# A change to a kernel

A Trainium2 kernel in raw Bass. Each change is traced through the code before it is run; then its result is given, and at the end why.

## The kernel

This version passes the check below. Parts that the changes do not touch are left out, as marked.

~~~python
import numpy as np
import concourse.bass as bass
from concourse import mybir
from contextlib import ExitStack
F32, BF16, I32, U16 = mybir.dt.float32, mybir.dt.bfloat16, mybir.dt.int32, mybir.dt.uint16
ALU = mybir.AluOpType
ACT = mybir.ActivationFunctionType
AX = mybir.AxisListType
LANES = 128
TILES_U = 4
UNIT = LANES * TILES_U
UNITS_P = 2
# ... lines 13 to 17 left out
WINDOW = LANES
BANK = 512
NODE_P = 112
NODE_G = 4
GROUP = NODE_G * NODE_P
H_TILES = 4
H_GROUP = H_TILES * LANES
H_AHEAD = 2
# ... lines 26 to 29 left out
H_LAND = 23
H_ONE = 8
# ... lines 32 to 36 left out
CHUNK = 112
BUCKETS = 112
SIZES = [112, 112, 112, 112, 80, 80, 56, 40, 40, 40]
TILES_R = [5, 5, 5, 5, 4, 4, 3, 2, 2, 2]
LOOPED = 4
PACED = 5
TOGETHER = {5: 1, 4: 2, 3: 2, 2: 4, 1: 4}
CAP_T = 5
CAP = CAP_T * LANES
SPACE = CAP + LANES
FILLED = 384
# ... lines 48 to 54 stand in the diff
SLOT_T = 8
TAIL_MORE = 7
LOADS_AT = 1
# ... lines 58 to 62 left out
class Count:
    def __init__(self, base, per_iter=0, i=None):
        self.base, self.per_iter, self.i = base, per_iter, i
    def value(self, times=1, plus=0):
        fixed = self.base * times + plus
        return fixed if self.i is None else self.i * (self.per_iter * times) + fixed
    def over(self, ways):
        return Count(self.base // ways, self.per_iter // ways, self.i)
def wait_for(eng, sem, at, times=1, plus=0):
    v = at.value(times, plus)
    if at.i is None and v <= 0:
        return
    eng.wait_ge(sem, v)
def build(nc, n_nodes, n_edges, n_real, F, R, t):
    n_units = n_edges // UNIT
    n_pairs = n_units // UNITS_P
    n_tiles = n_edges // LANES
    rounds = len(SIZES)
# ... lines 81 to 89 left out
    n_h = -(-n_nodes // H_GROUP)
# ... lines 91 to 98 left out
    PREPS = 12
# ... lines 100 to 103 left out
    mid_step = CHUNK // 2
    first_item, first_sum = [0], [0]
    items_of = {}
    for r in range(rounds):
        some = TOGETHER[TILES_R[r]]
# ... lines 109 to 124 left out
    with ctx:
        def sb(name, shape, dt=F32, stack=ctx):
            return stack.enter_context(nc.sbuf_tensor(name, shape, dt))
        def ps(name, shape, dt=F32):
            return ctx.enter_context(nc.psum_tensor(name, shape, dt))
        def sem(name):
            return ctx.enter_context(nc.semaphore(name))
        ident = sb("ident", [LANES, LANES])
        ident_bf = sb("ident_bf", [LANES, LANES], BF16)
        before = sb("before", [LANES, LANES], BF16)
# ... lines 135 to 138 left out
        iota = sb("iota", [LANES, NODE_P])
# ... lines 140 to 145 left out
        w_f2 = sb("w_f2", [F, F])
# ... lines 147 to 149 left out
        bias_w = sb("bias_w", [F, 1])
# ... lines 151 to 160 left out
        win_limit = sb("win_limit", [1, n_pairs])
# ... lines 162 to 175 left out
        counts = sb("counts", [1, rounds + 1, BUCKETS])
        attr = sb("attr", [LANES, 2, PAIR])
        ends = sb("ends", [LANES, 2, PAIR], U16)
        win = sb("win", [LANES, 2, PARTS * F], BF16)
# ... lines 180 to 186 stand in the diff
        place_max = sb("place_max", [LANES, RING, TILES_U])
        start_at = sb("start_at", [LANES, RING, TILES_U])
        onehot = sb("onehot", [LANES, RING, TILES_U, BUCKETS], BF16)
        product = sb("product", [LANES, TILES_U, BUCKETS], BF16)
        pair_hot = sb("pair_hot", [LANES, 2, BUCKETS], BF16)
        unit_hot = sb("unit_hot", [LANES, RING, BUCKETS], BF16)
        stats = sb("stats", [LANES, 2, H_TILES, 6])
        mean_var = sb("mean_var", [LANES, n_h * H_TILES, 2])
        rstd = sb("rstd", [LANES, n_h * H_TILES])
        shift = sb("shift", [LANES, n_h * H_TILES])
        with ExitStack() as ahead_only:
            x_all = sb("x_all", [LANES, n_h * H_TILES, F], F32, ahead_only)
            hn = sb("hn", [LANES, 2, H_TILES, F], F32, ahead_only)
            hT = sb("hT", [F, 2, H_TILES, LANES], F32, ahead_only)
            h_rest = sb("h_rest", [LANES, H_TILES, F], F32, ahead_only)
            h_parts = sb("h_parts", [LANES, H_DEEP, H_TILES, PARTS, F], BF16, ahead_only)
        agg = sb("agg", [F, rows_l, NODE_P])
        seg = sb("seg", [LANES, SEGS, SLOT_T, ROW])
        seg_hot = sb("seg_hot", [LANES, SEGS, SLOT_T, NODE_P])
# ... lines 206 to 224 stand in the diff
        s_src, s_dst, s_weight = sem("s_src"), sem("s_dst"), sem("s_weight")
        s_weights = sem("s_weights")
# ... lines 227 to 239 left out
        s_prep = sem("s_prep")
# ... lines 241 to 251 left out
        s_hn, s_hT, s_hTs, s_hm, s_h0, s_hr, s_h1, s_h2 = (
            sem(n) for n in ("s_hn", "s_hT", "s_hTs", "s_hm", "s_h0", "s_hr", "s_h1", "s_h2"))
# ... lines 254 to 257 left out
        s_scat = [sem(f"s_scat{k}") for k in range(RING)]
        s_segld = [sem(f"s_segld{k}") for k in range(SEGS)]
        s_z, s_gelu, s_smu, s_w, s_pick, s_ph, s_hg, s_prod, s_turn, s_msg, s_key = (
            sem(n) for n in ("s_z", "s_gelu", "s_smu", "s_w", "s_pick", "s_ph", "s_hg", "s_prod", "s_turn", "s_msg", "s_key"))
        s_hot, s_pair, s_units, s_rank, s_place, s_idx, s_total, s_count = (
            sem(n) for n in ("s_hot", "s_pair", "s_units", "s_rank", "s_place", "s_idx", "s_total", "s_count"))
        s_seghot, s_seg, s_agg = sem("s_seghot"), sem("s_seg"), sem("s_agg")
        g_ld, g_win, g_z, g_gelu, g_smu, g_w, g_ph, g_hg, g_msg, g_keyed, g_hot, g_seg, g_agg, g_clear = (
            sem(n) for n in ("g_ld", "g_win", "g_z", "g_gelu", "g_smu", "g_w", "g_ph", "g_hg", "g_msg", "g_keyed", "g_hot",
                             "g_seg", "g_agg", "g_clear"))
# ... lines 268 to 278 left out
        bucket_rows = [sorted_rows[b * buf_rows:(b + 1) * buf_rows, :].rearrange("(l a) f -> l a f", a=SPACE) for b in range(BUFS)]
        lots = [(0, spray), (spray, full_lanes)]
# ... lines 281 to 296 stand in the diff
            return g if st.i is None and st.rnd == 0 and H_AHEAD <= g < n_h else None
        def prep_at(st):
            k = st.c - (PREP_FIRST if st.rnd == 0 else 0)
            return k if st.i is None and 0 <= k < PREPS and st.rnd + 1 < chunks else None
        class Item:
            def __init__(self, rnd, j, i=None, per=0):
                self.rnd, self.tiles, self.some = rnd, TILES_R[rnd], TOGETHER[TILES_R[rnd]]
                self.x = Count(first_item[rnd] + j, per, i)
                self.slot = (first_item[rnd] + j) % SEGS
                self.bucket = j * self.some if i is None else i * per + j
# ... lines 307 to 313 stand in the diff
            def __init__(self, rnd, i, c):
                self.rnd, self.i, self.c = rnd, i, c
            def first(self, back):
                return starts[self.rnd] + self.c - back
            def has(self, back=0):
                return self.i is not None or 0 <= self.first(back) < n_units
            def at(self, back=0):
                return Count(self.first(back), BODY if self.i is not None else 0, self.i)
            def pair(self, back=0):
                return Count(self.first(back) // 2, BODY // 2 if self.i is not None else 0, self.i)
            def rnd_of(self, back=0):
                return self.rnd if self.first(back) >= starts[self.rnd] or self.i is not None else self.rnd - 1
            def opens(self, back=0):
                return self.i is None and self.has(back) and self.first(back) in starts
            def chunk(self, back=0):
                return self.first(back) // CHUNK if self.i is None and self.has(back) and self.first(back) % CHUNK == 0 else None
            def q(self, back=0):
                return (self.c - back) // 2 % 2
            def v(self, back=0):
# ... lines 333 to 338 stand in the diff
                return [Item(self.rnd - 1, self.c - SEG_LAG - back, self.i, BODY)] if self.rnd > 0 else []
            def group(self, back=0):
                g = self.first(back) - n_units - SEG_LAG
                return g if self.i is None and 0 <= g < n_groups else None
        def beats(eng, step, tail=True):
            for rnd in range(rounds):
# ... lines 345 to 350 left out
            for c in range(SEG_LAG + n_groups + TAIL_MORE if tail else 2):
                step(Beat(rounds, None, c))
        def stored(slot, units):
            return sum(min(TILES_U, max(0, real_tiles - n * TILES_U)) for n in range(slot, units, RING))
# ... lines 355 to 361 left out
        def _(sp):
# ... lines 363 to 374 left out
            def load_ends(p, q):
                if p.i is None and 2 * p.base % CHUNK == 0:
                    sp.wait_ge(s_e16[2 * p.base // CHUNK], 16)
# ... lines 378 to 395 left out
            sp.dma_start(w_f2[:, :], t["w_f2T"]).then_inc(s_w_f2, 16)
            sp.dma_start(bias_w[:, :], t["biases"][0, 0, :].unsqueeze(1)).then_inc(s_w_f2, 16)
# ... lines 398 to 408 left out
            def load_pair(p, q):
# ... lines 410 to 421 left out
                sp.dma_start(win[:, q, :], h3[bass.ds(first, WINDOW), :]).then_inc(s_win[q], 16)
            def load_buckets(it):
                if it.x.i is None and it.x.base == first_item[it.rnd]:
                    for k in range(RING):
                        sp.wait_ge(s_scat[k], 16 * stored(k, starts[it.rnd + 1]))
                    for b in range(H_DEEP):
                        sp.wait_ge(s_hst[b], 16 * ((n_h + H_DEEP - 1 - b) // H_DEEP))
                wait_for(sp, s_seg, it.x, 1, 1 - SEGS)
                sp.sem_inc(s_carry, 1)
                rows = bucket_rows[it.rnd % BUFS][bass.ds(it.bucket, it.some), 0:it.tiles * LANES, :]
                sp.dma_start(seg[:, it.slot, 0:it.some * it.tiles, :].rearrange("p (l n) f -> p l (n f)", l=it.some),
                             rows.rearrange("l (p n) f -> p l (n f)", n=it.tiles)).then_inc(s_segld[it.slot], 16)
            def step(st):
# ... lines 435 to 440 left out
                if st.i is None and st.rnd == chunks and st.c == 0:
                    sp.wait_ge(s_prep, PREPS * chunks)
# ... lines 443 to 464 left out
            def everywhere():
                sp.wait_ge(s_z, n_units)
                sp.wait_ge(s_ph, n_units)
# ... lines 468 to 477 left out
        def _(pool):
# ... lines 479 to 483 left out
            pool.iota(lane[:, :], pattern=[[0, 1]], base=0, channel_multiplier=1,
                      allow_small_or_imprecise_dtypes=True)
            pool.iota(iota[:, :], pattern=[[1, NODE_P]], base=0, channel_multiplier=0,
# ... lines 487 to 493 stand in the diff
            pool.memset(ident[:, :], 0.0)
            pool.memset(ident_bf[:, :], 0.0).then_inc(s_pool, 1)
            pool.wait_ge(s_pool, 2)
            for m in (ident, ident_bf):
                pool.affine_select(out=m[:, :], in_=m[:, :], compare_op=ALU.not_equal, fill=1.0, base=0,
                                   pattern=[[-1, LANES]], channel_multiplier=1).then_inc(s_pool, 1)
            pool.affine_select(out=before[:, :], in_=before[:, :], compare_op=ALU.is_gt, fill=0.0, base=0,
                               pattern=[[1, LANES]], channel_multiplier=-1).then_inc(s_pool2, 1)
            pool.affine_select(out=not_before[:, :], in_=not_before[:, :], compare_op=ALU.is_ge, fill=0.0, base=0,
                               pattern=[[-1, LANES]], channel_multiplier=1).then_inc(s_pool2, 1)
            def scatter(n, slot, tiles=TILES_U):
# ... lines 505 to 507 left out
                if n.i is not None or FREE <= n.base <= n_units - 3:
                    wait_for(pool, s_w, n, 1, 3)
                elif n.base >= FREE:
                    pool.wait_ge(s_w, n_units)
                pool.sem_inc(s_go, 1)
                for k in range(tiles):
                    pool.indirect_dma_start(out=sorted_rows[:, :],
                                            out_offset=bass.IndirectOffsetOnAxis(ap=row_idx[:, slot, k:k + 1], axis=0),
                                            in_=msg[:, slot, k, :], in_offset=None).then_inc(s_scat[slot], 16)
            def step(st):
                if st.opens(2) and st.has(2):
                    if 0 < st.rnd_of(2) < BUFS:
                        pool.wait_ge(s_zero[st.rnd_of(2)], 16 * BUCKETS)
                    if st.rnd_of(2) >= BUFS:
                        pool.wait_ge(s_seg, first_item[st.rnd_of(2) - BUFS + 1])
# ... lines 523 to 527 left out
            def add_bias(g, turn):
                deep, times = g % DEEP, turn * (n_groups // DEEP) + g // DEEP + 1
                pool.wait_ge(s_xl[deep], 48 * times)
                pool.tensor_tensor(x_out[:, deep, :, :], x_out[:, deep, :, :], bias_o2[:, :].unsqueeze(1).to_broadcast([NODE_P, NODE_G, F]),
                                   ALU.add).then_inc(s_xb, 1)
# ... lines 533 to 535 left out
            def everywhere():
                rows = seg[:, :, :, :].rearrange("p a b c -> p (a b c)").bitcast(BF16)[:, 0:TILES_U * PARTS * F].rearrange(
                    "p (k f) -> p k f", k=TILES_U)
                pool.wait_ge(s_seg, first_item[rounds])
# ... lines 540 to 550 left out
        def _(act):
# ... lines 552 to 554 left out
            def cast_round(r):
# ... lines 556 to 558 left out
                act.copy(dst_u[:, :], dst_i[:, :]).then_inc(s_cast, 1)
# ... lines 560 to 563 left out
            def deviations(lo, hi):
                act.wait_ge(s_ag, hi)
                cols = slice(lo * H_TILES, hi * H_TILES)
                act.activation(rstd[:, cols], mean_var[:, cols, 1], ACT.Sqrt, bias=eps[:, :]).then_inc(s_sqrt, 1)
            def normalize(g):
                act.wait_ge(s_shift, min(g, H_AHEAD) + 1)
                if g >= 2:
                    act.wait_ge(s_hT, g - 1)
                for k in range(H_TILES):
                    last = act.activation(hn[:, g % 2, k, :], x_all[:, g * H_TILES + k, :], ACT.Relu,
                                          bias=shift[:, g * H_TILES + k:g * H_TILES + k + 1],
                                          scale=rstd[:, g * H_TILES + k:g * H_TILES + k + 1])
                last.then_inc(s_hn, 1)
            def transposed(g):
# ... lines 578 to 584 stand in the diff
                    act.wait_ge(s_hst[g % H_DEEP], 16 * (g // H_DEEP))
                act.copy(h_parts[:, g % H_DEEP, :, 0, :], h_bank(g)[:, :, :]).then_inc(s_h0, 1)
            def second_part(g):
                act.wait_ge(s_hr, g + 1)
                act.copy(h_parts[:, g % H_DEEP, :, 1, :], h_rest[:, :, :]).then_inc(s_h1, 1)
            def store_h(g):
                act.wait_ge(s_h2, g + 1)
                act.dma_start(h3_view[:, g * H_TILES:(g + 1) * H_TILES, :],
                              h_parts[:, g % H_DEEP, :, :, :].rearrange("p n s f -> p n (s f)")).then_inc(s_hst[g % H_DEEP], 16)
            def fill(b, bucket):
                rows = sorted_rows[bass.ds(b * buf_rows + bucket * SPACE + FILLED, fill_rows), :]
# ... lines 596 to 604 left out
            deviations(1, H_AHEAD)
            normalize(1)
            first_part(0)
            second_part(0)
# ... lines 609 to 615 left out
            def keys(n, slot, rnd):
                wait_for(act, s_scat[slot], n.over(RING), 16 * TILES_U)
                act.activation(msg[:, slot, :, F], node_p[:, bass.ds(n.value(TILES_U), TILES_U)], ACT.Copy,
# ... lines 619 to 625 stand in the diff
                wait_for(act, s_scat[slot], n.over(RING), 16 * TILES_U)
                for k in range(TILES_U):
                    last = act.activation(msg[:, slot, k, 0:F], p_m[:, k, :], ACT.Copy, scale=weight[:, bass.ds(n.value(TILES_U, k), 1)])
                last.then_inc(s_msg, 1)
            def limits(n, slot, rnd):
                wait_for(act, s_idx, n, 1, 1 - RING)
                tiles = bass.ds(n.value(TILES_U), TILES_U)
                act.activation(place_max[:, slot, :], node_l[:, tiles], ACT.Identity, scale=float(SPACE), bias=last_row[:, rnd:rnd + 1])
                act.activation(start_at[:, slot, :], earlier[:, tiles], ACT.Copy).then_inc(s_limit, 1)
            def step(st):
                if st.rnd == 0 and st.i is None and st.c == 0:
                    gelu_of(st.at(), st.v())
                    act.wait_ge(s_last, 1)
                    act.wait_ge(s_prep, PREPS - 1)
# ... lines 640 to 646 stand in the diff
                    for k in range(4):
                        fill(0, k)
                    return
                if st.rnd == 0 and st.i is None and st.c == CHECK_FROM + 2:
                    act.wait_ge(s_prep, PREPS)
                    load_round(1)
                if st.has(0):
                    gelu_of(st.at(), st.v())
                if st.i is None and st.rnd == 0 and st.c == H_SQRT:
                    deviations(H_AHEAD, n_h)
                if h_at(st, 0) is not None:
# ... lines 658 to 667 stand in the diff
                    load_round(st.rnd + 1)
                if prep_at(st) == 6:
# ... lines 670 to 672 left out
                if st.has(0) and st.rnd == 0:
                    n = st.c if st.i is None else st.i * BODY + st.c
                    b = 1 if st.i is not None or st.c >= mid_step else 0
                    for k in range(2):
# ... lines 677 to 691 stand in the diff
                    limits(st.at(), st.ring(), st.rnd)
                if st.rnd == 0 and st.i is None and st.c == H_STATS:
                    first_part(1)
                if st.rnd == 0 and st.i is None and st.c == H_STATS + 1:
                    second_part(1)
# ... lines 697 to 700 left out
            def hidden_out(g, turn):
                b, n = g % 2, turn * n_groups + g
# ... lines 703 to 705 left out
                inner = p_u[b][:, :, :].rearrange("p a n -> p (a n)")[:, 0:GROUP]
                act.activation(hid_gelu[:, b, :], inner, ACT.Gelu, scale=SMU_S, bias=bias_gelu[:, :])
                act.activation(hid_lin[:, b, :], inner, ACT.Identity, scale=SMU_L, bias=bias_lin[:, :]).then_inc(s_oe, 1)
# ... lines 709 to 734 left out
        def _(dve):
# ... lines 736 to 740 left out
            def node_stats(g):
                dve.wait_ge(s_x[chunk_of[g]], 32 if x_chunks[chunk_of[g]][1] * H_TILES > h_full else 16)
# ... lines 743 to 761 left out
            def rest_of_h(g):
                dve.wait_ge(s_h0, g + 1)
                if g >= 1:
                    dve.wait_ge(s_h2, g)
                dve.tensor_tensor(h_rest[:, :, :], h_bank(g)[:, :, :],
                                  h_parts[:, g % H_DEEP, :, 0, :], ALU.subtract).then_inc(s_hr, 1)
            def third_part(g):
                dve.wait_ge(s_h1, g + 1)
                dve.tensor_tensor(h_parts[:, g % H_DEEP, :, 2, :], h_rest[:, :, :], h_parts[:, g % H_DEEP, :, 1, :], ALU.subtract).then_inc(s_h2, 1)
            def prepare(r, k):
# ... lines 772 to 776 left out
                dve.wait_ge(s_prep, PREPS * r + k)
# ... lines 778 to 808 left out
                last.then_inc(s_prep, 1)
# ... lines 810 to 824 left out
            dve.tensor_scalar(w_f2[:, :], w_f2[:, :], SMU_W, None, ALU.mult).then_inc(s_scaled, 1)
            rest_of_h(0)
            dve.wait_ge(s_pool, 4)
            dve.tensor_copy(p_iota[:, 0:NODE_P], iota[:, :]).then_inc(s_iota, 1)
# ... lines 829 to 832 left out
            dve.tensor_scalar(win_row[:, :], win_i[:, :], lane[:, :], None, ALU.add).then_inc(s_win_row, 1)
# ... lines 834 to 843 left out
            def set_limits():
# ... lines 845 to 847 left out
                dve.tensor_scalar(w_o2[:, :], w_o2[:, :], SMU_W, None, ALU.mult).then_inc(s_scaled_out, 1)
# ... lines 849 to 855 left out
            def smu(n, v):
                wait_for(dve, s_gelu, n, 1, 1)
                wait_for(dve, s_w, n, 1, -1)
                dve.scalar_tensor_tensor(act1[:, v, :], p_z[:, :], SMU_L, gelu[:, v, :], ALU.mult, ALU.add).then_inc(s_smu, 1)
# ... lines 860 to 863 left out
            def bucket_of(n, slot):
                wait_for(dve, s_rank, n, 1, 2 - RING)
                dve.tensor_tensor(onehot[:, slot, :, :], p_iota[:, 0:BUCKETS].unsqueeze(1).to_broadcast([LANES, TILES_U, BUCKETS]),
                                  node_l[:, bass.ds(n.value(TILES_U), TILES_U)].unsqueeze(2).to_broadcast([LANES, TILES_U, BUCKETS]),
                                  ALU.is_equal).then_inc(s_hot, 1)
            def units_of(n, slot):
                wait_for(dve, s_hot, n, 1, 1)
                dve.tensor_tensor(pair_hot[:, :, :], onehot[:, slot, 0:2, :], onehot[:, slot, 2:4, :], ALU.add).then_inc(s_pair, 1)
# ... lines 872 to 881 stand in the diff
                wait_for(dve, s_idx, n, 1, -1)
                wait_for(dve, s_limit, n, 1, 1)
                for k in range(TILES_U):
                    last = dve.tensor_tensor_reduce(out=product[:, k, :], in0=onehot[:, slot, k, :], in1=p_pos[:, 0:BUCKETS],
                                                    scale=1.0, scalar=start_at[:, slot, k:k + 1], op0=ALU.mult, op1=ALU.add,
                                                    accum_out=place[:, v, k:k + 1])
                if half:
                    last = dve.scalar_tensor_tensor(counts[:, rounds, :], p_pos[0:1, 0:BUCKETS], float(CAP - FILLED), seed_row[:, 0, :],
                                                    ALU.add, ALU.subtract)
                last.then_inc(s_place, 1)
            def row_numbers(n, v, slot):
                wait_for(dve, s_place, n, 1, 1)
                wait_for(dve, s_scat[slot], n.over(RING), 16 * TILES_U)
                dve.tensor_tensor(row_idx[:, slot, :], place[:, v, :], place_max[:, slot, :], ALU.min).then_inc(s_idx, 1)
            def totals(rnd):
# ... lines 897 to 899 left out
                else:
                    dve.scalar_tensor_tensor(counts[:, rnd, :], p_pos[0:1, 0:BUCKETS],
                                             float((CAP + FILLED) // 2 + (CAP - FILLED) // 2 - LANES * TILES_R[rnd]),
                                             seed_row[:, rnd % BUFS, :], ALU.add, ALU.subtract).then_inc(s_count, 1)
            def bucket_hot(it):
                wait_for(dve, s_segld[it.slot], it.x.over(SEGS), 16, 16)
                wait_for(dve, s_seg, it.x, 1, 1 - SEGS)
                n = it.some * it.tiles
                dve.scalar_tensor_tensor(seg_hot[:, it.slot, 0:n, :], seg[:, it.slot, 0:n, F:F + 1].to_broadcast([LANES, n, NODE_P]),
                                         -float(LANES * (it.rnd + 1)),
                                         p_iota[:, 0:NODE_P].unsqueeze(1).to_broadcast([LANES, n, NODE_P]), ALU.add, ALU.is_equal
                                         ).then_inc(s_seghot, 1)
            def gather_sum(it):
# ... lines 913 to 919 stand in the diff
                    dve.tensor_tensor(rows, rows, new, ALU.add).then_inc(s_agg, 1)
            def step(st):
                if st.has() and st.v() == 0:
                    wait_for(dve, s_ends[st.q()], st.pair().over(2), 16, 16)
                for it in st.items():
                    bucket_hot(it)
                if st.rnd == 0 and st.i is None and st.c == 0:
                    dve.wait_ge(s_prep, 4)
                    smu(st.at(), st.v())
                    bucket_of(st.at(), st.ring())
                    units_of(st.at(), st.ring())
                    pick_target(st.at(), st.pair(), st.q(), st.v())
                    rest_of_first()
                    return
# ... lines 934 to 945 stand in the diff
                    smu(st.at(), st.v())
                    pick_target(st.at(), st.pair(), st.q(), st.v())
                    bucket_of(st.at(), st.ring())
# ... lines 949 to 962 stand in the diff
                    third_part(1)
                if st.rnd == 0 and st.i is None and st.c == CHECK_FROM:
                    dve.wait_ge(s_low, 1)
                    prepare(0, PREPS - 1)
# ... lines 967 to 973 left out
                    node_moments(stats_at(st, 1))
                if st.i is None and st.rnd == 0 and st.c == H_SQRT + 1:
# ... lines 976 to 985 stand in the diff
                    check()
                if st.group(3) is not None:
# ... lines 988 to 990 left out
            def check():
                most = (CAP - FILLED) / 2
                dve.wait_ge(s_count, rounds)
# ... lines 994 to 997 left out
                dve.tensor_reduce(reach[:, 3:4], counts[:, rounds, :], axis=AX.X, op=ALU.max, apply_absolute_value=True)
                link(dve.tensor_reduce(reach[:, 4:5], counts[:, BUFS:rounds, :].rearrange("p r l -> p (r l)"), axis=AX.X, op=ALU.max))
                dve.tensor_scalar(reach[:, 0:1], reach[:, 0:1], most, None, ALU.add)
                link(dve.tensor_scalar(reach[:, 1:2], reach[:, 1:2], most + 0.5 - WINDOW / 2, None, ALU.add))
                link(dve.tensor_reduce(reach[:, 5:6], reach[:, 0:5], axis=AX.X, op=ALU.max))
                dve.tensor_scalar(general[:, :], reach[:, 5:6], most + 0.5, None, ALU.is_gt).then_inc(s_flag, 1)
            def smu_out(g, turn):
# ... lines 1005 to 1008 left out
                dve.tensor_tensor(hid[:, b, :], hid_gelu[:, b, :], hid_lin[:, b, :], ALU.add).then_inc(s_os, 1)
            def output(g, turn):
# ... lines 1011 to 1013 left out
                dve.tensor_tensor(x_out[:, deep, :, :], p_out[b][0:NODE_P, :].rearrange("p (k n) -> p k n", k=NODE_G),
                                  x_out[:, deep, :, :], ALU.add).then_inc(s_of, 1)
            beats(dve, step)
            def everywhere():
                dve.memset(agg[:, :, :], 0.0).then_inc(g_clear, 1)
                dve.wait_ge(g_clear, 1)
                with dve.Fori(0, n_units) as u:
                    dve.wait_ge(g_gelu, u + 1)
                    dve.scalar_tensor_tensor(act1[:, 0, :], p_z[:, :], SMU_L, gelu[:, 0, :], ALU.mult, ALU.add).then_inc(g_smu, 1)
                    dve.tensor_scalar(g_p1[:, :], node_p[:, bass.ds(u * TILES_U, TILES_U)], 1.0, None, ALU.add)
                    dve.wait_ge(g_w, u + 1)
                    dve.wait_ge(g_hg, u + 1)
                    dve.tensor_tensor(msg[:, 0, :, 0:F], p_m[:, :, :], hg[:, 0, :, :], ALU.mult).then_inc(g_msg, 1)
                    dve.wait_ge(g_msg, u + 1)
                    for l in range(BUCKETS):
                        dve.scalar_tensor_tensor(g_key[:, l % 2, :], node_l[:, bass.ds(u * TILES_U, TILES_U)], float(l), g_p1[:, :],
                                                 ALU.is_equal, ALU.mult).then_inc(g_keyed, 1)
                        dve.wait_ge(g_keyed, u * BUCKETS + (l + 1))
                        dve.scalar_tensor_tensor(seg_hot[:, 0, 0:TILES_U, :],
                                                 g_key[:, l % 2, :].unsqueeze(2).to_broadcast([LANES, TILES_U, NODE_P]), -1.0,
# ... lines 1034 to 1040 stand in the diff
                    if g >= 1:
                        output(g - 1, 1)
            if_general(dve, everywhere)
        @block.tensor
        def _(pe):
            pe.wait_ge(s_pool, 4)
# ... lines 1047 to 1060 stand in the diff
            transpose_nodes(0)
            pe.wait_ge(s_w_in, 16)
            first_layer(0)
            pe.wait_ge(s_attr_ones, 1)
            pe.wait_ge(s_w_f1, 32)
            def filter1(n, p, q, v):
                if v == 0:
                    wait_for(pe, s_attr[q], p.over(2), 16, 16)
                wait_for(pe, s_smu, n)
# ... lines 1070 to 1082 stand in the diff
                    wait_for(pe, s_win[q], p.over(2), 16, 16)
                wait_for(pe, s_pick, n, 1, 1)
                wait_for(pe, s_hg, n)
                for part in range(PARTS):
                    last = pe.matmul(p_h[:, :, :].rearrange("f k e -> f (k e)"), win[:, q, part * F:(part + 1) * F], pick[:, v, :],
                                     start=(part == 0), stop=(part == PARTS - 1))
                last.then_inc(s_ph, 1)
            def counted(slot, rnd):
                return pe.matmul(p_pos[:, 0:BUCKETS], not_before[:, :], unit_hot[:, slot, :], start=False, stop=False,
                                 skip_group_check=True)
            def rank(n, slot, rnd, opens):
                wait_for(pe, s_units, n, 1, 1)
                wait_for(pe, s_place, n)
                if opens:
                    if rnd > 0:
                        counted((slot - 1) % RING, rnd - 1).then_inc(s_total, 1)
# ... lines 1099 to 1101 left out
                else:
                    counted((slot - 1) % RING, rnd)
                pe.matmul(p_pos[:, 0:BUCKETS], before[:, :], unit_hot[:, slot, :], start=False, stop=False,
                          skip_group_check=True).then_inc(s_rank, 1)
# ... lines 1106 to 1115 stand in the diff
                last.then_inc(s_seg, 1)
            def hidden(g, turn):
                b, n = g % 2, turn * n_groups + g
                if turn == 0:
                    pe.wait_ge(s_agg, first_sum[rounds - 1] + g + 1)
                if n > 1:
                    pe.wait_ge(s_oe, n - 1)
                pe.matmul(p_u[b][:, :, :].rearrange("p a n -> p (a n)")[:, 0:GROUP], w_o1[:, :],
                          agg[:, g * NODE_G:(g + 1) * NODE_G, :], start=True, stop=True).then_inc(s_u, 1)
            def last_layer(g, turn):
                b, n = g % 2, turn * n_groups + g
# ... lines 1127 to 1133 left out
            def step(st):
                if st.rnd == 0 and st.i is None and st.c == 1:
# ... lines 1136 to 1139 left out
                    rank(st.at(1), st.ring(1), st.rnd_of(1), st.opens(1))
                    targets(st.at(1), st.pair(1), st.q(1), st.v(1))
                    filter1(st.at(), st.pair(), st.q(), st.v())
                    transpose_nodes(1)
                    return
                if st.rnd == rounds - 1 and st.c == 0:
                    pe.wait_ge(s_ld, 16 * N_LD)
# ... lines 1147 to 1166 stand in the diff
                if st.group(2) is not None:
                    hidden(st.group(2), 0)
# ... lines 1169 to 1171 left out
            def everywhere():
# ... lines 1173 to 1175 left out
                with pe.Fori(0, n_units) as u:
# ... lines 1177 to 1179 left out
                    for k in range(TILES_U):
                        for part in range(PARTS):
                            last = pe.matmul(p_h[:, k, :], ident_bf[:, :], rows[:, k, part * F:(part + 1) * F],
# ... lines 1183 to 1185 left out
                    for k in range(TILES_U):
                        pe.matmul(p_m[:, k, :], ident[:, :], bias_f2[:, :], start=(k == 0), stop=False)
                    for k in range(TILES_U):
                        last = pe.matmul(p_m[:, k, :], act1[:, 0, k * LANES:(k + 1) * LANES], w_f2[:, :],
                                         start=False, stop=(k == TILES_U - 1))
                    last.then_inc(g_w, 1)
# ... lines 1192 to 1198 stand in the diff
                for g in range(n_groups + 1):
                    if g < n_groups:
# ... lines 1201 to 1204 left out
def kernel(**inputs):
# ... lines 1206 to 1208 left out
    n_nodes, F = x.shape
# ... lines 1210 to 1216 left out
    def col(a):
# ... lines 1218 to 1246 left out
~~~

## The check

Each version is built for the chip and then run in the instruction-level simulator with its race detector on. The run must end, and the outputs must be finite and agree with the reference within bounds. A version can fail by a data race, a semaphore race, a deadlock, NaN or inf, wrong values, a read of memory that it has not written, or a refusal by the build. The simulator fills memory that was never written with NaN and refuses most reads of bytes that still belong to an earlier tile.

## Change 1, to the kernel above

~~~diff
--- before.py
+++ after.py
@@ -48,7 +48,9 @@
 BUFS = 3
 SEG_LAG = 8
 PEEL = 3
-PEEL_FIRST = 22
+PEEL_FIRST = 28
+SWITCH = 24
+H_EVERY = 3
 PREP_FIRST = 60
 RING = 4
 SEGS = 4
@@ -180,7 +182,7 @@
         gelu = sb("gelu", [F, 2, UNIT])
         act1 = sb("act1", [F, 2, UNIT])
         pick = sb("pick", [LANES, 2, UNIT], BF16)
-        hg = sb("hg", [LANES, 2, TILES_U, F])
+        hg = sb("hg", [LANES, RING, TILES_U, F])
         msg = sb("msg", [LANES, RING, TILES_U, ROW])
         row_idx = sb("row_idx", [LANES, RING, TILES_U], I32)
         place = sb("place", [LANES, 2, TILES_U])
@@ -206,19 +208,20 @@
         x_out = sb("x_out", [NODE_P, DEEP, NODE_G, F])
         hid_gelu = gelu[:, :, 0:GROUP]
         hid = act1[:, :, 0:GROUP]
-        hid_lin = hg[:, :, :, :].rearrange("p b k f -> p b (k f)")[:, :, 0:GROUP]
+        hid_lin = hg[:, 0:2, :, :].rearrange("p b k f -> p b (k f)")[:, :, 0:GROUP]
         g_dst = sb("g_dst", [LANES, TILES_U], I32)
         g_p1 = sb("g_p1", [LANES, TILES_U])
         g_key = sb("g_key", [LANES, 2, TILES_U])
         p_z = ps("p_z", [LANES, BANK])
-        p_w = ps("p_w", [F, TILES_U, LANES])
+        p_w = [ps(f"p_w{v}", [F, TILES_U, LANES]) for v in range(2)]
         p_h = ps("p_h", [F, TILES_U, LANES])
         p_m = ps("p_m", [LANES, TILES_U, F])
-        p_u = [p_w, p_h]
+        p_u = [p_w[0], p_h]
         p_pos = ps("p_pos", [LANES, BANK])
         p_iota = ps("p_iota", [LANES, BANK])
         p_out = [p_z, p_pos]
-        p_seg = [ps(f"p_seg{v}", [LANES, BANK]) for v in range(2)]
+        p_seg = ps("p_seg", [LANES, BANK])
+        p_sums = [p_seg, p_w[1][:, :, :].rearrange("p k n -> p (k n)")]
         s_x = [sem(f"s_x{k}") for k in range(len(x_chunks))]
         s_xpad = sem("s_xpad")
         s_ld = sem("s_ld")
@@ -281,16 +284,16 @@
         last_groups = last_rows // NODE_G
         assert last_groups * NODE_G == last_rows
         def h_bank(g):
-            return p_seg[1][:, :].rearrange("p (k n) -> p k n", k=H_TILES)
+            return p_seg[:, :].rearrange("p (k n) -> p k n", k=H_TILES)
         def peel(rnd):
             return PEEL_FIRST if rnd == 0 else PEEL if rnd < LOOPED else SIZES[rnd] // BODY
         def h_ready(p):
-            return 1 if p < H_ONE else min(n_h, H_AHEAD + max(0, p - H_LAND))
+            return 1 if p < H_ONE else min(n_h, H_AHEAD + max(0, p - H_LAND) // 2)
         def h_at(st, lag):
             at = st.c - H_FROM - lag
-            if st.i is not None or st.rnd > 0 or at < 0 or at % 2:
+            if st.i is not None or st.rnd > 0 or at < 0 or at % H_EVERY:
                 return None
-            g = H_AHEAD + at // 2
+            g = H_AHEAD + at // H_EVERY
             return g if g < n_h else None
         def stats_at(st, lag):
             g = H_AHEAD + st.c - H_STATS - lag
@@ -307,7 +310,8 @@
                 pair = self.some == 1
                 self.opens, self.closes = not pair or j % 2 == 0, not pair or j % 2 == 1
                 self.n = Count(first_sum[rnd] + (j // 2 if pair else j), per // 2, i)
-                self.bank = (first_sum[rnd] + (j // 2 if pair else j)) % 2
+                self.last = rnd == rounds - 1
+                self.bank = j % 2 if self.last else 0
                 self.col = j % 2 * NODE_P if pair else 0
                 self.wide = 2 if pair else self.some
         class Beat:
@@ -333,6 +337,10 @@
                 return (self.c - back) % 2
             def ring(self, back=0):
                 return (self.c - back) % RING
+            def behind(self, early):
+                if self.rnd == 0 and self.i is None and self.c <= SWITCH:
+                    return early if self.c < SWITCH else None
+                return early + 1
             def items(self, back=0):
                 if self.i is None:
                     return [Item(r, j) for r, j in items_of.get(self.first(back), ())]
@@ -487,7 +495,7 @@
                       allow_small_or_imprecise_dtypes=True)
             pool.iota(iota_bf[:, :], pattern=[[1, BUCKETS]], base=0, channel_multiplier=0,
                       allow_small_or_imprecise_dtypes=True)
-            pool.iota(win_limit[:, :], pattern=[[H_GROUP, n_pairs]], base=H_GROUP * (H_AHEAD - H_LAND) - WINDOW, channel_multiplier=0,
+            pool.iota(win_limit[:, :], pattern=[[H_GROUP // 2, n_pairs]], base=H_GROUP * H_AHEAD - H_GROUP // 2 * (H_LAND + 1) - WINDOW, channel_multiplier=0,
                       allow_small_or_imprecise_dtypes=True)
             pool.iota(seed_row[:, :, :], pattern=[[buf_rows // SPACE, BUFS], [1, BUCKETS]], base=0, channel_multiplier=0,
                       allow_small_or_imprecise_dtypes=True)
@@ -578,7 +586,7 @@
                 act.wait_ge(s_hT, g + 1)
                 if g >= 2:
                     act.wait_ge(s_hm, g - 1)
-                act.copy(hT[:, g % 2, :, :], p_seg[0][:, :].rearrange("p (k n) -> p k n", k=H_TILES)).then_inc(s_hTs, 1)
+                act.copy(hT[:, g % 2, :, :], p_seg[:, :].rearrange("p (k n) -> p k n", k=H_TILES)).then_inc(s_hTs, 1)
             def first_part(g):
                 act.wait_ge(s_hm, g + 1)
                 if g >= H_DEEP:
@@ -619,7 +627,7 @@
                                bias=float(LANES * (rnd + 1))).then_inc(s_key, 1)
             def take_targets(n, v):
                 wait_for(act, s_ph, n, 1, 1)
-                wait_for(act, s_turn, n, 1, -1)
+                wait_for(act, s_turn, n, 1, 1 - RING)
                 act.copy(hg[:, v, :, :], p_h[:, :, :]).then_inc(s_hg, 1)
             def weigh(n, slot):
                 wait_for(act, s_turn, n, 1, 1)
@@ -640,7 +648,7 @@
                     limits(st.at(), st.ring(), st.rnd)
                     return
                 if st.rnd == 0 and st.i is None and st.c == 1:
-                    take_targets(st.at(1), st.v(1))
+                    take_targets(st.at(1), st.ring(1))
                     gelu_of(st.at(), st.v())
                     limits(st.at(), st.ring(), st.rnd)
                     transposed(1)
@@ -658,10 +666,10 @@
                     normalize(h_at(st, 0))
                 if h_at(st, 2) is not None:
                     transposed(h_at(st, 2))
+                if h_at(st, 3) is not None:
+                    first_part(h_at(st, 3))
                 if h_at(st, 4) is not None:
-                    first_part(h_at(st, 4))
-                if h_at(st, 5) is not None:
-                    second_part(h_at(st, 5))
+                    second_part(h_at(st, 4))
                 if h_at(st, H_STORE) is not None:
                     store_h(h_at(st, H_STORE))
                 if prep_at(st) == 0 and st.rnd > 0:
@@ -677,15 +685,16 @@
                         fill(b, (n - b * mid_step) * 2 + k)
                 if st.has(0) and st.rnd == 1:
                     fill(2, st.c if st.i is None else st.i * BODY + st.c)
-                if st.chunk(2):
-                    act.wait_ge(s_prep, PREPS * (st.chunk(2) + 1))
-                    if st.chunk(2) == 1:
+                back = st.behind(2)
+                if back and st.chunk(back):
+                    act.wait_ge(s_prep, PREPS * (st.chunk(back) + 1))
+                    if st.chunk(back) == 1:
                         act.wait_ge(s_weights, 16)
-                if st.has(2):
-                    keys(st.at(2), st.ring(2), st.rnd_of(2))
-                    weigh(st.at(2), st.ring(2))
+                if back and st.has(back):
+                    keys(st.at(back), st.ring(back), st.rnd_of(back))
+                    weigh(st.at(back), st.ring(back))
                 if st.has(1):
-                    take_targets(st.at(1), st.v(1))
+                    take_targets(st.at(1), st.ring(1))
                 if st.has(0):
                     if st.chunk() is not None:
                         act.wait_ge(s_prep, PREPS * (st.chunk() + 1))
@@ -872,10 +881,10 @@
                 wait_for(dve, s_pair, n, 1, 1)
                 wait_for(dve, s_rank, n, 1, 2 - RING)
                 dve.tensor_tensor(unit_hot[:, slot, :], pair_hot[:, 0, :], pair_hot[:, 1, :], ALU.add).then_inc(s_units, 1)
-            def product_of(n, v):
+            def product_of(n, v, slot):
                 wait_for(dve, s_hg, n, 1, 1)
                 wait_for(dve, s_w, n, 1, 1)
-                dve.scalar_tensor_tensor(hg[:, v, :, :], p_w[:, :, :], bias_w[:, :], hg[:, v, :, :], ALU.add, ALU.mult
+                dve.scalar_tensor_tensor(hg[:, slot, :, :], p_w[v][:, :, :], bias_w[:, :], hg[:, slot, :, :], ALU.add, ALU.mult
                                          ).then_inc(s_prod, 1)
             def places(n, v, slot, half):
                 wait_for(dve, s_rank, n, 1, 1)
@@ -913,7 +922,7 @@
                 wait_for(dve, s_seg, it.x, 1, 1)
                 first = it.bucket - (it.wide - it.some)
                 rows = agg[:, bass.ds(first, it.wide), :]
-                new = p_seg[it.bank][:, 0:it.wide * NODE_P].rearrange("p (l n) -> p l n", n=NODE_P)
+                new = p_sums[it.bank][:, 0:it.wide * NODE_P].rearrange("p (l n) -> p l n", n=NODE_P)
                 if it.rnd == 0:
                     dve.tensor_copy(rows, new).then_inc(s_agg, 1)
                 else:
@@ -934,12 +943,15 @@
                 if st.rnd == 0 and st.i is None and st.c == 1:
                     places(st.at(1), st.v(1), st.ring(1), False)
                     row_numbers(st.at(1), st.v(1), st.ring(1))
-                    product_of(st.at(1), st.v(1))
+                    product_of(st.at(1), st.v(1), st.ring(1))
                     smu(st.at(), st.v())
                     pick_target(st.at(), st.pair(), st.q(), st.v())
                     bucket_of(st.at(), st.ring())
                     units_of(st.at(), st.ring())
                     return
+                for it in st.items(2)[1:]:
+                    if it.closes:
+                        gather_sum(it)
                 if st.chunk() is not None:
                     dve.wait_ge(s_prep, PREPS * (st.chunk() + 1))
                 if st.has():
@@ -949,14 +961,16 @@
                     units_of(st.at(), st.ring())
                 if st.i is None and st.c == 1 and st.rnd >= 1:
                     totals(st.rnd - 1)
-                if st.has(1):
-                    places(st.at(1), st.v(1), st.ring(1), st.i is None and st.rnd == 0 and st.c == mid_step + 1)
-                for it in st.items(1):
+                for it in st.items(1)[:1]:
                     if it.closes:
                         gather_sum(it)
                 if st.has(1):
+                    places(st.at(1), st.v(1), st.ring(1), st.i is None and st.rnd == 0 and st.c == mid_step + 1)
+                if st.has(1):
                     row_numbers(st.at(1), st.v(1), st.ring(1))
-                    product_of(st.at(1), st.v(1))
+                back = st.behind(1)
+                if back and st.has(back):
+                    product_of(st.at(back), st.v(back), st.ring(back))
                 if st.rnd == 0 and st.i is None and st.c == H_STATS:
                     rest_of_h(1)
                 if st.rnd == 0 and st.i is None and st.c == H_STATS + 1:
@@ -976,10 +990,10 @@
                     node_scale(H_AHEAD, n_h, H_AHEAD + 1)
                 if st.i is None and st.rnd == 0 and st.c == H_SQRT + 2:
                     node_shift(H_AHEAD, n_h, H_AHEAD + 1)
-                if h_at(st, 6) is not None:
-                    third_part(h_at(st, 6))
-                if h_at(st, 4) is not None:
-                    rest_of_h(h_at(st, 4))
+                if h_at(st, 5) is not None:
+                    third_part(h_at(st, 5))
+                if h_at(st, 3) is not None:
+                    rest_of_h(h_at(st, 3))
                 if prep_at(st) is not None:
                     prepare(st.rnd + 1, prep_at(st))
                 if st.i is None and st.rnd == rounds and st.c == 2:
@@ -1034,7 +1048,7 @@
                                                  iota[:, :].unsqueeze(1).to_broadcast([LANES, TILES_U, NODE_P]), ALU.add, ALU.is_equal
                                                  ).then_inc(g_hot, 1)
                         dve.wait_ge(g_seg, u * BUCKETS + (l + 1))
-                        dve.tensor_tensor(agg[:, l, :], agg[:, l, :], p_seg[0][:, 0:NODE_P], ALU.add).then_inc(g_agg, 1)
+                        dve.tensor_tensor(agg[:, l, :], agg[:, l, :], p_seg[:, 0:NODE_P], ALU.add).then_inc(g_agg, 1)
                 for g in range(n_groups + 1):
                     if g < n_groups:
                         smu_out(g, 1)
@@ -1047,14 +1061,12 @@
             def transpose_nodes(g):
                 pe.wait_ge(s_hn, g + 1)
                 if g >= 1:
-                    pe.wait_ge(s_hTs, g)
+                    pe.wait_ge(s_hr, g)
                 for k in range(H_TILES):
-                    last = pe.transpose(p_seg[0][:, k * LANES:(k + 1) * LANES], hn[:, g % 2, k, :], ident[:, :])
+                    last = pe.transpose(p_seg[:, k * LANES:(k + 1) * LANES], hn[:, g % 2, k, :], ident[:, :])
                 last.then_inc(s_hT, 1)
             def first_layer(g):
                 pe.wait_ge(s_hTs, g + 1)
-                if g >= 1:
-                    pe.wait_ge(s_hr, g)
                 for k in range(H_TILES):
                     last = pe.matmul(h_bank(g)[:, k, :], hT[:, g % 2, k, :], w_in[:, :], start=True, stop=True)
                 last.then_inc(s_hm, 1)
@@ -1070,13 +1082,13 @@
                 pe.matmul(p_z[:, :], w_f1[:, :], attr[:, q, v * UNIT:(v + 1) * UNIT], start=True, stop=True).then_inc(s_z, 1)
             def filter2(n, v):
                 wait_for(pe, s_smu, n, 1, 1)
-                wait_for(pe, s_prod, n)
-                pe.matmul(p_w[:, :, :].rearrange("f k e -> f (k e)"), w_f2[:, :], act1[:, v, :], start=True, stop=True).then_inc(s_w, 1)
-            def turn(n, v):
+                wait_for(pe, s_prod, n, 1, -1)
+                pe.matmul(p_w[v][:, :, :].rearrange("f k e -> f (k e)"), w_f2[:, :], act1[:, v, :], start=True, stop=True).then_inc(s_w, 1)
+            def turn(n, slot):
                 wait_for(pe, s_prod, n, 1, 1)
                 wait_for(pe, s_msg, n)
                 for k in range(TILES_U):
-                    last = pe.transpose(p_m[:, k, :], hg[:, v, k, :], ident[:, :])
+                    last = pe.transpose(p_m[:, k, :], hg[:, slot, k, :], ident[:, :])
                 last.then_inc(s_turn, 1)
             def targets(n, p, q, v):
                 if v == 0:
@@ -1106,10 +1118,14 @@
             def bucket_sum(it):
                 wait_for(pe, s_segld[it.slot], it.x.over(SEGS), 16, 16)
                 wait_for(pe, s_seghot, it.x, 1, 1)
-                if it.opens:
+                if it.last and it.bucket > 0:
                     wait_for(pe, s_agg, it.n, 1, -1)
+                elif it.opens:
+                    wait_for(pe, s_agg, it.n)
+                if it.last and it.bucket == it.some:
+                    pe.wait_ge(s_prod, n_units)
                 for l in range(it.some):
-                    out = p_seg[it.bank][:, it.col + l * NODE_P:it.col + (l + 1) * NODE_P]
+                    out = p_sums[it.bank][:, it.col + l * NODE_P:it.col + (l + 1) * NODE_P]
                     for k in range(it.tiles):
                         last = pe.matmul(out, seg[:, it.slot, l * it.tiles + k, 0:F], seg_hot[:, it.slot, l * it.tiles + k, :],
                                          start=(k == 0), stop=(k == it.tiles - 1))
@@ -1147,20 +1163,23 @@
                     pe.wait_ge(s_scaled_out, 1)
                 if st.has():
                     filter1(st.at(), st.pair(), st.q(), st.v())
-                for it in st.items(1):
+                for it in st.items(1)[:1]:
                     bucket_sum(it)
-                if st.has(2):
-                    turn(st.at(2), st.v(2))
+                back = st.behind(2)
+                if back and st.has(back):
+                    turn(st.at(back), st.ring(back))
                 if st.has(1):
                     rank(st.at(1), st.ring(1), st.rnd_of(1), st.opens(1))
                     targets(st.at(1), st.pair(1), st.q(1), st.v(1))
                     filter2(st.at(1), st.v(1))
+                for it in st.items(1)[1:]:
+                    bucket_sum(it)
                 if st.rnd == 0 and st.i is None and st.c == H_STATS - 1:
                     first_layer(1)
                 if h_at(st, 1) is not None:
                     transpose_nodes(h_at(st, 1))
-                if h_at(st, 3) is not None:
-                    first_layer(h_at(st, 3))
+                if h_at(st, 2) is not None:
+                    first_layer(h_at(st, 2))
                 if st.i is None and st.rnd == rounds and st.c == 1:
                     pe.wait_ge(s_place, n_units)
                     counted((n_units - 1) % RING, rounds - 1).then_inc(s_total, 1)
@@ -1192,7 +1211,7 @@
                     for l in range(BUCKETS):
                         pe.wait_ge(g_hot, u * BUCKETS + (l + 1))
                         for k in range(TILES_U):
-                            last = pe.matmul(p_seg[0][:, 0:NODE_P], msg[:, 0, k, 0:F], seg_hot[:, 0, k, :],
+                            last = pe.matmul(p_seg[:, 0:NODE_P], msg[:, 0, k, 0:F], seg_hot[:, 0, k, :],
                                              start=(k == 0), stop=(k == TILES_U - 1))
                         last.then_inc(g_seg, 1)
                 pe.wait_ge(g_agg, n_units * BUCKETS)
~~~

### Trace

1. The hunks, in order.
 - `PEEL_FIRST` 22→28, new `SWITCH = 24` and `H_EVERY = 3`.
 - `hg` goes from 2 to `RING` slots. `hid_lin` uses `hg[:, 0:2]`.
 - PSUM: `p_w` becomes two tensors, `p_seg` one. `p_sums = [p_seg, p_w[1]]`, `p_u[0] = p_w[0]`.
 - `h_bank`, `h_ready`, `h_at` and `win_limit`: one h bank, a group each 3 beats.
 - `Item.bank`, `Item.last`; `Beat.behind`.
 - Scalar engine: `transposed` source, `take_targets` turn wait and slot, h lags, `keys`/`weigh` by `behind(2)`.
 - Vector engine: `product_of` slot and `behind(1)`, split gathers, h lags.
 - Tensor engine: `transpose_nodes` wait, `first_layer` wait removed, `filter2`, `turn`, `bucket_sum`, order in `step`.
 - General path: `p_seg[0]` becomes `p_seg`.

2. PSUM space. Before: p_z, p_w, p_h, p_m, p_pos, p_iota, two p_seg = 8 banks. After: p_z, two p_w, p_h, p_m, p_pos, p_iota, p_seg = 8, the 8 banks of 2 KiB the Trainium skill gives. SBUF: `hg` adds 2·4·F·4 bytes, 4096 per partition if F = 128. The total cannot be formed, since many allocations are left out.

3. `PEEL_FIRST = 28`. Rounds ≥ LOOPED use `SIZES[rnd] // BODY`, so peel counts BODY trips. BODY is not printed. 80, 56 and 40 suggest 4, giving 28·4 = 112, the whole of round 0. Rounds from 4 on already have all trips peeled. The loop lines are left out, so whether an empty loop is emitted cannot be read; no failure follows from printed lines.

4. Does `behind` skip or repeat a unit? Product: c=23 back 1 gives unit 22; c=24 gives None; c=25 back 2 gives unit 23. Turn and weigh: c=23 back 2 gives 21; c=24 none; c=25 back 3 gives 22. Later rounds always have early+1; round 1, c=0, back 3 gives unit 109, following 108 at c=111. The last unit 783 needs tail c=2 for turn and weigh. The vector `beats(dve, step)` has the tail. For tensor, `st.group(2)` in `step` needs it as well. The scalar call is left out. A two-beat tail there would lose unit 783, but its hidden stage suggests the full tail.

5. hg ring. `take_targets(n)` waits s_turn ≥ n+1-4 = n-3, so turn(n-4), last reader of slot n%4, is complete. n=4: s_turn ≥ 1. Round starts are multiples of 4, so `(c-back) % RING` equals n%4 across rounds. `product_of` and `turn` use the same slot, with s_hg and s_prod ≥ n+1. This closes.

6. p_w pair. `filter2(n)` waits `s_prod, n, 1, -1`, s_prod ≥ n-1: products 0..n-2 complete, and n-2 is the previous user of `p_w[n%2]`. Unit 2 waits for 1, unit 783 for 782. Parity is preserved since all sizes are even. act1[v] is guarded by `wait_for(dve, s_w, n, 1, -1)`. Closed.

7. Cycle through one steady beat c? Tensor: filter1(c) needs smu(c-1); turn(c-3) needs product(c-3) of vector beat c-1; rank(c-1) and targets(c-1) need beat c-1 work; filter2(c-1) needs product(c-3). Scalar: gelu(c), then weigh(c-3) on turn(c-3), then take_targets(c-1) on targets(c-1). Vector: product(c-2) needs filter2(c-2) and hg(c-2). All point backwards or to earlier places in the same beat. Scatter(n) waits s_w ≥ n+3, filter2(n+2) in beat n+3; slot reuse by row_numbers(n+4) is in vector beat n+5. No cycle.

8. SP waits for a round's scatters before its first bucket load. For unit s-1 the old code already needed filter2(s+1), tensor beat s+2. Weigh(s-1) now comes in scalar beat s+2, behind gelu(s+2), which needs filter1(s+2), already ahead of filter2(s+1). The SP demand does not grow.

9. One bank for the h chain. Transpose(g) writes p_seg after s_hr ≥ g. `rest_of_h(g-1)` waited s_h0 ≥ g, so both readers of the previous result are done. `transposed(g)` reads after s_hT ≥ g+1; `first_layer(g)` writes after s_hTs ≥ g+1. The removed `s_hTs, g` wait is implied by first_layer(g-1) ahead of it. The removed `s_hr, g` wait moved into transpose. Closed for data.

10. Order of the h chain with start a: scalar a normalize, tensor a+1 transpose, scalar a+2 hT copy, tensor a+2 first_layer at the end of its beat, scalar a+3 first part, vector a+3 rest, scalar a+4 second part, vector a+5 third part. Next transpose at a+4 needs the rest from a+3; next rest at a+6 needs the third part from a+5. At start, transpose(1) needs rest_of_h(0), in the vector preamble. No cycle. h_parts: first_part(g) needs store(g-H_DEEP); the span grows from 2 to 3 beats per group while first_part moves only one earlier, so the margin is not smaller.

11. Does h end inside round 0, and do window loads agree? n_nodes is unprinted; 112 buckets of 112 bound it at 12544, so n_h ≤ 25 and the last start is H_FROM+66. H_FROM and H_STORE are not printed. Old group 2+k was demanded near unit 48+2k with store at H_FROM+2k+H_STORE; now the demand is 50+4k against 3k, so slack grows. If H_FROM+H_STORE is below about 44, the last store is by c=110. `win_limit[p]` = 512·(2+(p-24)/2)-128, and floor((p-23)/2) ≥ (p-24)/2, so a 128-row window ends within the `h_ready` rows. p=25: limit 1152, end 1280, three groups = 1536.

12. `h_ready` now reaches 25 only at p=69, unit 138, beyond the round-1 peel. Can looped loads outrun it? `load_buckets` for the first item waits for every s_hst, and that item belongs to unit 120, inside the peel to 124. SP therefore has all h stored before its loop.

13. Bucket sums on one bank. A pair's even item opens and waits s_agg ≥ n: all former sums gathered. The odd item writes columns 112..223; its start clears bits, not the finished even data, as the Trainium skill's PSUM page states. The first item takes p_seg from h: s_seghot and s_segld follow rest_of_h(24) on the vector engine and the h stores.

14. Two items in one beat, round 3 over round 4 (112 items in 80 beats). Closing then opening: the second waits for the first's gather, now before `places` in the same vector beat, behind smu, pick, bucket and unit work that the earlier tensor instructions feed. Opening then closing: the gather is `items(2)[1:]` at the next beat's start, behind `bucket_hot`. That needs s_seg ≥ x-2 for its second item x+1, i.e. item x-3, run in the previous tensor beat. No cycle. In loops `[1:]` is empty. `[:1]` and `[1:]` partition every list, keeping s_agg order.

15. Last round: item j waits s_agg ≥ n-1, freeing bank j%2. Item 1 takes p_w[1] after `s_prod ≥ n_units`; item 0 waits s_agg ≥ n. Width is 4·112 = 448 ≤ 512. `hidden` takes p_w[0] after turn(783) waited s_prod ≥ 784. `hid_lin` overwrites slots 0 and 1, whose turns precede s_u on the tensor engine.

16. Forecast: no fault found in printed lines. The riskiest new access is the shared p_seg bank, closed by `pe.wait_ge(s_hr, g)` and `wait_for(pe, s_agg, it.n)`; the residue is unseen constants, SBUF space and the scalar tail. A pass is expected.

Verdict before the run: it passes the check (chance of passing: 80 in 100).

### Result

The version passed the check. It also gave the right result on a Trainium2 chip.

## Why change 1 passed

A near version deadlocked:

~~~text
DeadlockException: Deadlock detected!
simulate(): machine quiescent with 25 timeline(s) still parked — deadlock:
  Core 0: PE waits for DVE, DVE waits for PE.
  The program has branches, so an instruction said to be still to come may never run.
  Core 0: PE is stuck at I-47971 (Matmult, kernel.py:1127): s_agg (Sem207) is 169 and must be >= 170. DVE I-32402 (TensorTensor, kernel.py:929) would add 1, but comes 9 instructions after I-32396, where DVE is stuck; 306 more instructions would add to it.
[cut]
~~~

From that version to this one:

~~~diff
--- before.py
+++ after.py
@@ -950,4 +950,7 @@
                     units_of(st.at(), st.ring())
                     return
+                for it in st.items(2)[1:]:
+                    if it.closes:
+                        gather_sum(it)
                 if st.chunk() is not None:
                     dve.wait_ge(s_prep, PREPS * (st.chunk() + 1))
@@ -959,9 +962,9 @@
                 if st.i is None and st.c == 1 and st.rnd >= 1:
                     totals(st.rnd - 1)
+                for it in st.items(1)[:1]:
+                    if it.closes:
+                        gather_sum(it)
                 if st.has(1):
                     places(st.at(1), st.v(1), st.ring(1), st.i is None and st.rnd == 0 and st.c == mid_step + 1)
-                for it in st.items(1):
-                    if it.closes:
-                        gather_sum(it)
                 if st.has(1):
                     row_numbers(st.at(1), st.v(1), st.ring(1))
@@ -1161,5 +1164,5 @@
                 if st.has():
                     filter1(st.at(), st.pair(), st.q(), st.v())
-                for it in st.items(1):
+                for it in st.items(1)[:1]:
                     bucket_sum(it)
                 back = st.behind(2)
@@ -1170,4 +1173,6 @@
                     targets(st.at(1), st.pair(1), st.q(1), st.v(1))
                     filter2(st.at(1), st.v(1))
+                for it in st.items(1)[1:]:
+                    bucket_sum(it)
                 if st.rnd == 0 and st.i is None and st.c == H_STATS - 1:
                     first_layer(1)
~~~

The version most easily breaks where two bucket items fall in one beat while `p_seg` is the only bank. The near run shows it. PE needs `s_agg` >= 170 and finds 169. That is `wait_for(pe, s_agg, it.n)` for sum 170. Rounds 0 to 2 give 3 · 56 = 168 sums, so this is the third sum of round 3, with 112 items spread over 80 beats. The beat closes sum 169 and opens sum 170.

In the near version PE ran both items before `rank`, and DVE ran `places` before `gather_sum`. `places` waits `s_rank`, and `rank` stood behind the blocked sum. The pending gather stood behind `places`. The message names PE, DVE and the missing gather. That DVE was parked inside `places` is likely, since the message does not say what I-32396 waits for.

The passing code gathers `st.items(1)[:1]` before `places`, and PE runs `st.items(1)[1:]` after `rank` and `filter2`. The second item's gather waits for `st.items(2)[1:]` in the next beat. Each wait on the shared bank is then fed by work that needs no later PE instruction. Neither half of this split was run alone. The deciding rule comes from the code: an in-order queue must not hold the producer of a wait behind the waiter's own later work. The pass on the chip was reported for this version.

The trace in hindsight. The forecast was right. Step 14 decided it: it picked "round 3 over round 4 (112 items in 80 beats)" and "Closing then opening", the very case in the near message, and closed it with the gather "now before `places`". Recounted, sum 170 is the third of round 3. Step 3 rested on a guessed BODY of 4; steps 10 and 11 on unprinted `H_FROM` and `H_STORE`; step 4 on the left-out scalar tail; step 2 on an untotalled SBUF. The pass settles these for the test's inputs: no hang, no missed last unit, and the memory fits.

To carry over. When accumulation banks are merged, take a beat that closes one sum and opens the next, and check that the gather the second sum waits for does not queue behind a wait fed by a later instruction of the blocked tensor queue.
